# A change to a kernel

A Trainium2 kernel in Tile for eight cores. Each change is traced through the code before it is run; then its result is given, and at the end why.

## The inputs

From the reference program:

~~~python
kernel_name = 'mk_adj_preln_d2_adj_256_b15b07'
~~~

The reference program's inputs, by name, type and shape, before any split over the cores:

~~~text
x: bfloat16 [64, 256, 256]
adj: bfloat16 [64, 256, 256]
L0_gnn_w_se: bfloat16 [3, 256]
L0_gnn_b_se: bfloat16 [3]
L0_gnn_conv1_w: bfloat16 [256, 256, 1]
L0_gnn_bn1_g: bfloat16 [256]
L0_gnn_bn1_b: bfloat16 [256]
L0_gnn_bn1_m: bfloat16 [256]
L0_gnn_bn1_v: bfloat16 [256]
L0_gnn_conv2_w: bfloat16 [256, 256, 17]
L0_gnn_bn2_g: bfloat16 [256]
L0_gnn_bn2_b: bfloat16 [256]
L0_gnn_bn2_m: bfloat16 [256]
L0_gnn_bn2_v: bfloat16 [256]
L0_gnn_w_msg: bfloat16 [256, 256]
L0_gnn_b_msg: bfloat16 [256]
L0_gnn_w_ih: bfloat16 [768, 512]
L0_gnn_b_ih: bfloat16 [768]
L0_gnn_w_hh: bfloat16 [768, 256]
L0_gnn_b_hh: bfloat16 [768]
L1_gnn_weight: bfloat16 [512, 256]
L1_gnn_bias: bfloat16 [256]
~~~

## The kernel

This version passes the check below.

~~~python
import contextlib
from concourse import mybir, bass
from concourse.libnrt import PhysicalAddress, get_dma_mask_from_physical, logical_to_physical_core_id
AF = mybir.ActivationFunctionType
ALU = mybir.AluOpType
BF = mybir.dt.bfloat16
F32 = mybir.dt.float32
EPS = 1e-5
ARMS = 512
GROUPS = [list(range(8))]
O_W2, O_SL, O_IH, O_HH, O_US, O_X, O_D, O_E, O_UG, O_XC = 0, 4352, 0, 6144, 9472, 16640, 25344, 36224, 46016, 103360
def input_shard_spec():
    sh = ("core_a", "core_b", "hbm")
    return {"x": (sh, None, None), "adj": (sh, None, None), "L0_gnn_conv2_w": ("core_a", "hbm", None)}
def send_to_rank0(tc, cc, sem, dst, src):
    for arm in tc.SwitchCoreId([mybir.EngineType.Pool], n=ARMS):
        rank = arm.logical % 8
        to = logical_to_physical_core_id(arm.logical - rank, arm.node_id_4)
        pa = PhysicalAddress.from_phys(to, node_id=arm.node_id_4)
        cc.remote_dma(dst[:, rank], src, remote_sem=sem, pid=pa.pnc, routing_id=pa.rid,
                      dma_engine_mask=get_dma_mask_from_physical(arm.pa.phys, to))
        if rank == 0:
            peers = [logical_to_physical_core_id(arm.logical + r, arm.node_id_4) for r in range(8)]
            total = sum(bin(get_dma_mask_from_physical(p, to)).count("1") for p in peers)
            cc.wait_inc(sem, total, acquire=[dst])
class Stream:
    def __init__(self, gen, t0, t1, work, after=(), lag=0.0):
        self.gen, self.t0, self.t1, self.work = gen, t0, t1, work
        self.after, self.lag = after, lag
        self.spent = self.ready = 0.0
        self.end = None
    def due(self):
        return self.t0 + (self.t1 - self.t0) * self.spent / self.work
    def start(self):
        if any(a.end is None for a in self.after):
            return None
        return max([self.ready] + [a.end + self.lag for a in self.after])
def schedule(streams):
    now = 0.0
    live = list(streams)
    while live:
        starts = [(st.start(), st) for st in live]
        starts = [(t, st) for t, st in starts if t is not None]
        now = max(now, min(t for t, _ in starts))
        st = min((x for t, x in starts if t <= now), key=lambda x: x.due())
        try:
            cost, delay = next(st.gen)
            now += cost
            st.spent += cost
            st.ready = now + delay
        except StopIteration:
            st.end = max(st.ready, 0.0)
            live.remove(st)
def chain(*gs):
    for g in gs:
        yield from g
def drain(g):
    for _ in g:
        pass
def kernel(tc, ins, outs):
    nc = tc.nc
    x, adj, out = ins["x"], ins["adj"], outs[0]
    NS = 8
    NP = NS // 2
    U = 34
    L = 8 * U
    sub, add, mult = ALU.subtract, ALU.add, ALU.mult
    PE = mybir.EngineType.PE
    with contextlib.ExitStack() as stack:
        cst = stack.enter_context(tc.sbuf_pool(name="cst", bufs=1))
        wk = stack.enter_context(tc.sbuf_pool(name="wk", bufs=2))
        ps = stack.enter_context(tc.psum_pool(name="ps", bufs=1))
        ov = stack.enter_context(tc.sbuf_pool(name="ov", bufs=1))
        def mmt(name="mm"):
            return ps.tile([128, 512], F32, name=name, tag="mm", bufs=6)
        def tpt(name="tp"):
            return ps.tile([128, 1024], BF, name=name, tag="tp", bufs=2)
        idn = cst.tile([128, 128], BF, name="idn")
        mhalf = cst.tile([128, 4], F32, name="mhalf")
        x_sb = cst.tile([128, 16, 256], BF, name="x_sb")
        xr = x[:, :, :].rearrange("b (t p) d -> p (b t) d", p=128)
        ar = adj[:, :, :].rearrange("b (t p) d -> p (b t) d", p=128)
        w2 = ov.tile([128, 128, 17], BF, name="w2", offset=O_W2)
        vec = cst.tile([128, 32], BF, name="vec")
        vrow = {}
        for nm in ("bn1_v", "bn2_v", "bn1_g", "bn2_g", "bn1_m", "bn2_m", "bn1_b", "bn2_b", "b_ih", "b_hh"):
            vrow[nm] = 2 * len(vrow) if nm != "b_hh" else 22
        row = 28
        def vload(eng, nm):
            src = ins["L0_gnn_" + nm]
            n = src.shape[0] // 128
            eng.dma_start(out=vec[:, vrow[nm]:vrow[nm] + n], in_=src[:].rearrange("(r p) -> p r", p=128))
        w1 = cst.tile([128, 2, 256], BF, name="w1")
        wse = cst.tile([128, 256], BF, name="wse")
        bse = cst.tile([128, 3], BF, name="bse")
        wm = cst.tile([128, 2, 256], BF, name="wm")
        adj_sb = ov.tile([128, NP, 4, 256], BF, name="adj_sb", offset=O_XC)
        bmb = cst.tile([128, 256], BF, name="bmb")
        brow = cst.tile([128, 256], BF, name="brow")
        wih = ov.tile([128, 6, 512], BF, name="wih", offset=O_IH)
        whh = ov.tile([128, 6, 256], BF, name="whh", offset=O_HH)
        wl1 = cst.tile([128, 4, 256], BF, name="wl1")
        SLR = [ov.tile([128, 1280], BF, name="SLR%d" % h, offset=(O_SL, O_XC + 4096)[h]) for h in range(2)]
        SL = [t[:, 0:1024].rearrange("p (s t m) -> p s t m", s=4, t=2) for t in SLR]
        SR = [t[:, 1024:1280].rearrange("p (t s c) -> p t s c", t=2, s=4) for t in SLR]
        def xload(eng, a, b):
            eng.dma_start(out=x_sb[:, a:b, :], in_=xr[:, a:b, :])
        xload(nc.sync, 0, 4)
        vload(nc.scalar, "bn2_v")
        vload(nc.sync, "bn1_v")
        vload(nc.scalar, "bn2_g")
        xload(nc.sync, 4, 8)
        nc.scalar.dma_start(out=w1[:], in_=ins["L0_gnn_conv1_w"][:, :, :].rearrange("(t p) i k -> p t (i k)", p=128))
        nc.sync.dma_start(out=w2[:], in_=ins["L0_gnn_conv2_w"][:, :, :])
        vload(nc.scalar, "bn1_g")
        xload(nc.sync, 8, 16)
        for p in range(0, NP, 2):
            nc.sync.dma_start(out=adj_sb[:, p:p + 2].rearrange("p a t d -> p (a t) d"), in_=ar[:, 4 * p:4 * p + 8, :])
        nc.gpsimd.memset(idn[:], 0.0)
        nc.gpsimd.affine_select(out=idn[:], in_=idn[:], compare_op=ALU.not_equal, fill=1.0, base=0,
                                pattern=[[-1, 128]], channel_multiplier=1)
        nc.gpsimd.memset(mhalf[:], -0.5)
        nc.gpsimd.memset(wse[:], 0.0)
        nc.vector.memset(brow[:], 0.0)
        vload(nc.scalar, "b_ih")
        vload(nc.scalar, "b_hh")
        nc.scalar.dma_start(out=wse[0:3, :], in_=ins["L0_gnn_w_se"][:, :])
        for nm in ("bn1_m", "bn1_b", "bn2_m", "bn2_b"):
            vload(nc.gpsimd, nm)
        nc.scalar.dma_start(out=bse[:], in_=ins["L0_gnn_b_se"][:].unsqueeze(0).to_broadcast([128, 3]))
        nc.sync.dma_start(out=wm[:], in_=ins["L0_gnn_w_msg"][:, :].rearrange("(t p) i -> p t i", p=128))
        nc.sync.dma_start(out=bmb[:], in_=ins["L0_gnn_b_msg"][:].unsqueeze(0).to_broadcast([128, 256]))
        nc.sync.dma_start(out=brow[0:1, :], in_=ins["L1_gnn_bias"][:].unsqueeze(0))
        nc.vector.memset(SLR[0][:], 0.0)
        def late_loads():
            yield
            nc.sync.dma_start(out=wih[:], in_=ins["L0_gnn_w_ih"][:, :].rearrange("(t p) i -> p t i", p=128))
            nc.sync.dma_start(out=whh[:], in_=ins["L0_gnn_w_hh"][:, :].rearrange("(t p) i -> p t i", p=128))
            nc.sync.dma_start(out=wl1[:], in_=ins["L1_gnn_weight"][:, :].rearrange("(t p) i -> p t i", p=128))
        X = [ov.tile([128, 2, 4, L], BF, name="X%d" % h, offset=O_X + 4352 * h) for h in range(2)]
        D = ov.tile([128, 2, 10, L], BF, name="D", offset=O_D)
        E = ov.tile([128, 2, 9, L], BF, name="E", offset=O_E)
        e0 = cst.tile([128, 128], BF, name="e0")
        def diag(h):
            v = SLR[h][:, 0:1152].rearrange("p (s x) -> p s x", x=288)
            return v[:, :, 0:256].rearrange("p s (t m) -> p s t m", t=2)
        def ones(h):
            nc.gpsimd.memset(diag(h)[:, :, :, 9:11], 1.0)
            nc.gpsimd.memset(SR[h][:, :, :, 11:13], 1.0)
        def fills():
            for h in range(2):
                xv = X[h][:].rearrange("p e q (r u) -> p (e q r) u", u=U)
                nc.gpsimd.memset(xv[:, :, 0:1], 0.0)
                nc.gpsimd.memset(xv[:, :, U - 1:U], 0.0)
                if h == 0:
                    ones(0)
                yield
            nc.gpsimd.memset(e0[:], 0.0)
            nc.gpsimd.memset(e0[0:1, :], 1.0)
            yield
        P1 = tc.manual_schedule(engines={PE, mybir.EngineType.SP, mybir.EngineType.DVE, mybir.EngineType.Pool, mybir.EngineType.Activation})
        P1.__enter__()
        bnv = cst.tile([128, 4], F32, name="bnv")
        sc = cst.tile([128, 4], F32, name="sc")
        bi = cst.tile([128, 4], F32, name="bi")
        sco = cst.tile([128, 1], F32, name="sco")
        vT = cst.tile([128, 32], F32, name="vT")
        brz = cst.tile([128, 4], F32, name="brz")
        bih, bhh = vrow["b_ih"], vrow["b_hh"]
        pid = nc.vector.partition_id()
        spid = nc.sync.snap(nc.sync.partition_id())
        g8 = nc.vector.snap((pid % 4 // 2) * 8)
        ot = nc.vector.snap(pid // 4)
        def vectors():
            nc.vector.tensor_scalar(bnv[:], vec[:, 0:4], EPS, None, op0=add)
            nc.gpsimd.tensor_tensor(bnv[:], bnv[:], mhalf[:], op=ALU.pow)
            yield
            nc.vector.tensor_tensor(sc[:], bnv[:], vec[:, 4:8], op=mult)
            nc.vector.tensor_copy(sco[:], sc[:, bass.ds(ot + 2, 1)])
            yield
            nc.vector.tensor_tensor(bi[:], sc[:], vec[:, 8:12], op=mult)
            nc.vector.tensor_tensor(bi[:], vec[:, 12:16], bi[:], op=sub)
            yield
            nc.vector.tensor_copy(vT[:, bih:28], vec[:, bih:28])
            nc.vector.tensor_tensor(brz[:], vec[:, bih:bih + 4], vec[:, bhh:bhh + 4], op=add)
            yield
        US = ov.tile([128, 28, 128], BF, name="US", offset=O_US)
        CUT = (0, 3, 9, 19, 28)
        UG = [ov.tile([128, 8, 128 * (b - a)], BF, name="UG%d" % q, offset=O_UG + 2048 * a) for q, (a, b) in enumerate(zip(CUT, CUT[1:]))]
        SLOT = (16, 19, 22, 25, 9, 3, 6, 12, 0, 15)
        def cweights():
            w2c = wk.tile([128, 128, 8], BF, name="w2c", tag="gT")
            w2t = wk.tile([128, 128], BF, name="w2t", tag="pb")
            nc.vector.tensor_scalar(w2c[:], w2[:, :, bass.ds(g8, 8)], sco[:, 0:1], None, op0=mult)
            nc.vector.tensor_scalar(w2t[:], w2[:, :, 16], sco[:, 0:1], None, op0=mult)
            yield
            tp = tpt()
            for k in range(8):
                nc.tensor.transpose(tp[:, k * 128:(k + 1) * 128], w2c[:, :, k], idn[:])
            nc.scalar.activation(US[:, 16:28].rearrange("p (k x) o -> p x k o", x=3)[:, 0:2],
                                 tp[:].rearrange("p (x k o) -> p x k o", x=2, k=4), AF.Copy)
            tp = tpt()
            nc.tensor.transpose(tp[:, 0:128], w2t[:], idn[:])
            yield
            c6 = US[:, 16:28].rearrange("p (a x) o -> p a x o", x=6)
            c3 = US[:, 0:15].rearrange("p (a x) o -> p a x o", x=3)
            ctx = tc.collective(replica_groups=GROUPS, shared_outs=[u[:] for u in UG], sems=4, alternate_barrier_sems=True)
            cc = ctx.__enter__()
            def send(q):
                a, b = CUT[q], CUT[q + 1]
                cc.remote_dma_broadcast_einops(UG[q][:], US[:, a:b].rearrange("p k o -> p (k o)"),
                                               remote_sem=cc.sems[q], repeat="R p f -> S p R f")
            nc.vector.tensor_tensor(c3[:, 1:3, 0:2], US[:, 16:22].rearrange("p (a x) o -> p a x o", x=3)[:, :, 0:2],
                                    US[:, 22:28].rearrange("p (a x) o -> p a x o", x=3)[:, :, 0:2], op=add)
            nc.vector.tensor_tensor(US[:, 0:2], US[:, 3:5], US[:, 6:8], op=add)
            nc.vector.tensor_tensor(c3[:, 0:3, 2], c3[:, 0:3, 0], c3[:, 0:3, 1], op=add)
            send(0)
            yield
            send(1)
            nc.vector.tensor_copy(US[:, 15], tp[:, 0:128])
            nc.vector.tensor_tensor(c3[:, 3:5, 0:2], c6[:, :, 0:2], c6[:, :, 3:5], op=add)
            nc.vector.tensor_tensor(c3[:, 3:5, 2], c3[:, 3:5, 0], c3[:, 3:5, 1], op=add)
            t3 = US[:, 16:28].rearrange("p (a x) o -> p a x o", x=3)
            nc.vector.tensor_tensor(t3[:, :, 2], t3[:, :, 0], t3[:, :, 1], op=add)
            send(2)
            send(3)
            for q in range(4):
                cc.wait_inc(cc.sems[q], 16, acquire=[UG[q][:]])
            ctx.__exit__(None, None, None)
            yield
        def wmat(m, x, v, i, o):
            sl = SLOT[m] + x
            q = max(j for j in range(4) if CUT[j] <= sl)
            c = (sl - CUT[q]) * 128
            return UG[q][:, 4 * o + 2 * v + i, c:c + 128]
        def copy(eng, o, i):
            if eng is nc.scalar:
                nc.scalar.activation(o, i, AF.Copy)
            else:
                nc.vector.tensor_copy(o, i)
        def wtrans(dst, src, nk, no, engs):
            for k0 in range(nk):
                tp = tpt()
                for o in range(no):
                    nc.tensor.transpose(tp[:, o * 128:(o + 1) * 128], src[:, o, k0 * 128:(k0 + 1) * 128], idn[:])
                copy(engs[k0 % len(engs)], dst[:, k0, :], tp[:, 0:no * 128])
                yield 0.066 * no, 0.2
        w1T = cst.tile([128, 2, 256], BF, name="w1T")
        wmT = cst.tile([128, 2, 256], BF, name="wmT")
        wsT = cst.tile([128, 2, 4], BF, name="wsT")
        wihT = cst.tile([128, 4, 768], BF, name="wihT")
        whhT = cst.tile([128, 2, 768], BF, name="whhT")
        def ln_stats(src, t0, nt):
            g = ln_steps(src, t0, nt)
            next(g)
            return next(g)
        def ln_steps(src, t0, nt):
            st = wk.tile([128, 4, 6], F32, name="st")
            mv = wk.tile([128, 4, 2], F32, name="mv")
            rs = wk.tile([128, 4], F32, name="rs")
            for t in range(nt // 2):
                nc.vector.bn_stats(st[:, t, :], src[:, t0 + t, :])
            yield
            for t in range(nt // 2, nt):
                nc.vector.bn_stats(st[:, t, :], src[:, t0 + t, :])
            for t in range(nt):
                nc.vector.bn_aggr(mv[:, t, :], st[:, t, :])
            nc.vector.tensor_scalar(rs[:, 0:nt], mv[:, 0:nt, 1], EPS, None, op0=add)
            nc.gpsimd.tensor_tensor(rs[:, 0:nt], rs[:, 0:nt], mhalf[:, 0:nt], op=ALU.pow)
            yield mv, rs
        def ln_apply(src, dst, t0, nt, mv, rs, pool_tiles=(), act_tiles=()):
            if pool_tiles or act_tiles:
                nm = wk.tile([128, 4], F32, name="nm")
                nc.vector.scalar_tensor_tensor(nm[:, 0:nt], mv[:, 0:nt, 0], -1.0, rs[:, 0:nt], op0=mult, op1=mult)
            for t in range(nt):
                if t in pool_tiles:
                    nc.gpsimd.tensor_scalar(dst[:, t, :], src[:, t0 + t, :], rs[:, t:t + 1], nm[:, t:t + 1],
                                            op0=mult, op1=add)
                elif t in act_tiles:
                    nc.scalar.activation(dst[:, t, :], src[:, t0 + t, :], AF.Identity, scale=rs[:, t:t + 1], bias=nm[:, t:t + 1])
                else:
                    nc.vector.tensor_scalar(dst[:, t, :], src[:, t0 + t, :], mv[:, t, 0:1], rs[:, t:t + 1], op0=sub, op1=mult)
        hT = [cst.tile([128, 2, 1024], BF, name="hT%d" % h) for h in range(2)]
        def head(p):
            lg = ln_steps(x_sb, 4 * p, 4)
            next(lg)
            if p == 1:
                yield
            mv, rs = next(lg)
            yield
            xn = wk.tile([128, 4, 256], BF, name="xn", tag="f32")
            ln_apply(x_sb, xn, 4 * p, 4, mv, rs, pool_tiles=(3,), act_tiles=(2,))
            yield
            tp = tpt()
            for i in range(2):
                for t in range(4):
                    nc.tensor.transpose(tp[:, i * 512 + t * 128:i * 512 + (t + 1) * 128], xn[:, t, i * 128:(i + 1) * 128], idn[:])
            if p == 1:
                nc.vector.tensor_scalar(hT[p // 2][:, :, (p % 2) * 512:(p % 2 + 1) * 512], tp[:].rearrange("p (i n) -> p i n", i=2), 0.0, None, op0=ALU.max)
            else:
                nc.scalar.activation(hT[p // 2][:, :, (p % 2) * 512:(p % 2 + 1) * 512], tp[:].rearrange("p (i n) -> p i n", i=2), AF.Relu)
            yield 0.5, 1.3
            for o in range(2):
                acc = mmt()
                for k in range(2):
                    nc.tensor.matmul(acc[:], w1T[:, k, o * 128:(o + 1) * 128], hT[p // 2][:, k, (p % 2) * 512:(p % 2 + 1) * 512],
                                     start=(k == 0), stop=(k == 1))
                s0 = 2 * (p % 2)
                nc.scalar.activation(X[p // 2][:].rearrange("p e q (i s u) -> p (e q) i s u", i=2, s=4)[:, :, o, s0:s0 + 2, 1:33],
                                     acc[:].rearrange("p (s u r) -> p r s u", s=2, r=8), AF.Relu,
                                     bias=bi[:, o:o + 1], scale=sc[:, o:o + 1])
            yield 1.05, 1.5
        def xform(h):
            V, G = nc.vector, nc.gpsimd
            xt = X[h]
            def nx(t, a, n):
                f = t[:].rearrange("p e q n -> p (e q n)")[:, a * L + 1:(a + n) * L + 1]
                return f.rearrange("p (a n) -> p a n", a=n)
            def bc(ap, n):
                return ap.unsqueeze(1).to_broadcast([128, n, L])
            def tt(eng, o, a, b):
                eng.tensor_tensor(o, a, b, op=sub)
            def ee(eng, a, b):
                tt(eng, E[:, 0, a - 1:b - 1], D[:, 0, a:b], D[:, 1, a:b])
                n = (b - a) * L - 1
                de, do, eo = (t.rearrange("p a n -> p (a n)") for t in (D[:, 0], D[:, 1], E[:, 1]))
                tt(eng, eo[:, (a - 1) * L:(a - 1) * L + n], de[:, a * L + 1:a * L + 1 + n], do[:, a * L:a * L + n])
            tt(V, E[:, 0, 0], xt[:, 0, 3], xt[:, 1, 3])
            tt(V, E[:, 1, 0:1], nx(xt, 3, 1), xt[:, 1, 3:4])
            tt(G, D[:, :, 4], xt[:, :, 1], xt[:, :, 3])
            tt(V, D[:, :, 2], xt[:, :, 2], xt[:, :, 3])
            ee(V, 2, 3)
            yield
            tt(V, D[:, 0, 3:6:2], xt[:, 1, 0:2], bc(xt[:, 0, 3], 2))
            tt(V, D[:, 1, 3:6:2], nx(xt, 0, 2), bc(xt[:, 1, 3], 2))
            tt(G, D[:, :, 0], xt[:, :, 0], xt[:, :, 1])
            tt(G, D[:, :, 1], xt[:, :, 2], xt[:, :, 1])
            ee(V, 3, 6)
            yield
            tt(V, D[:, :, 6:8], D[:, :, 0:2], D[:, :, 2:4])
            tt(V, D[:, 0, 8:10], D[:, 1, 0:2], D[:, 0, 2:4])
            tt(V, D[:, 1, 8:10], nx(D, 0, 2), D[:, 1, 2:4])
            ee(V, 6, 10)
            yield
        adjT = cst.tile([128, NS, 2, 256], BF, name="adjT")
        xnT = [cst.tile([128, 2, 1024], BF, name="xnT%d" % h) for h in range(2)]
        SLT = cst.tile([128, NS, 2, 128], BF, name="SLT")
        SRT = cst.tile([128, 2, 256], BF, name="SRT")
        def sprep(h):
            if h == 1:
                nc.vector.memset(SLR[1][:], 0.0)
                ones(1)
                yield 0.0, 0.0
            sp = mmt("sp")
            for j in range(8):
                c = j * 128
                for k in range(2):
                    nc.tensor.matmul(sp[:, j * 4:j * 4 + 4], hT[h][:, k, c:c + 128], wsT[:, k, :],
                                     start=(j == 0 and k == 0), stop=(j == 7 and k == 1), skip_group_check=True)
            s32 = wk.tile([128, 8, 3], F32, name="s32")
            nc.vector.tensor_tensor(s32[:], sp[:, 0:32].rearrange("p (j c) -> p j c", c=4)[:, :, 0:3],
                                    bse[:].unsqueeze(1).to_broadcast([128, 8, 3]), op=add)
            hl = wk.tile([128, 8, 8], BF, name="hl")
            sq = wk.tile([128, 8, 3], F32, name="sq")
            nsq = wk.tile([128, 8], F32, name="nsq")
            nc.vector.tensor_copy(hl[:, :, 0:3], s32[:])
            nc.vector.tensor_tensor(hl[:, :, 3:6], s32[:], hl[:, :, 0:3], op=sub)
            nc.vector.tensor_tensor(sq[:], s32[:], s32[:], op=mult)
            nc.vector.tensor_reduce(nsq[:], sq[:], axis=mybir.AxisListType.X, op=add, negate=True)
            nc.vector.tensor_copy(hl[:, :, 6], nsq[:])
            nc.vector.tensor_tensor(hl[:, :, 7], nsq[:], hl[:, :, 6], op=sub)
            hv = hl[:].rearrange("p (s t) c -> p s t c", t=2)
            R = SR[h].rearrange("p t s c -> p s t c")
            Lt = diag(h)
            nc.gpsimd.tensor_copy(R[:, :, :, 0:6], hv[:, :, :, 0:6])
            nc.gpsimd.tensor_copy(R[:, :, :, 6:9], hv[:, :, :, 0:3])
            nc.gpsimd.tensor_copy(R[:, :, :, 9:11], hv[:, :, :, 6:8])
            nc.gpsimd.tensor_scalar(Lt[:, :, :, 0:3], hv[:, :, :, 0:3], 2.0, None, op0=mult)
            nc.gpsimd.tensor_scalar(Lt[:, :, :, 3:9], hv[:, :, :, 0:6], 2.0, None, op0=mult)
            nc.gpsimd.tensor_copy(Lt[:, :, :, 11:13], hv[:, :, :, 6:8])
            yield 0.45, 5.0
            tp = tpt()
            for t in range(2):
                nc.tensor.transpose(tp[:, t * 128:(t + 1) * 128], SR[h][:, t].rearrange("p s c -> p (s c)"), idn[:])
            nc.vector.tensor_copy(SRT[:, h, :], tp[:, 0:256])
            tp = tpt()
            for s in range(4):
                for t in range(2):
                    c = (s * 2 + t) * 128
                    nc.tensor.transpose(tp[:, c:c + 128], SL[h][:, s, t, :], idn[:])
            nc.vector.tensor_copy(SLT[:, 4 * h:4 * h + 4, :, :].rearrange("p s t m -> p (s t m)"), tp[:])
            yield 0.66, 1.2
        def adjt(p):
            tp = tpt()
            for s in range(2):
                for m in range(2):
                    for n in range(2):
                        c = s * 512 + m * 256 + n * 128
                        nc.tensor.transpose(tp[:, c:c + 128], adj_sb[:, p, s * 2 + n, m * 128:(m + 1) * 128], idn[:])
            copy(nc.scalar, adjT[:, 2 * p:2 * p + 2, :, :].rearrange("p s m n -> p (s m n)"), tp[:])
            yield 0.53, 1.2
        def mp(p):
            AT = wk.tile([128, 2, 2, 256], BF, name="AT", tag="gT")
            msg = wk.tile([128, 2, 2, 256], BF, name="msg", tag="h2")
            for s in range(2):
                b = 2 * p + s
                dp = mmt("dp")
                for m in range(2):
                    nc.tensor.matmul(dp[:, m * 256:(m + 1) * 256], SLT[:, b, m, :], SRT[:, b // 4, :],
                                     start=(m == 0), stop=(m == 1), skip_group_check=True)
                nc.scalar.activation(AT[:, s, :, :].rearrange("p m n -> p (m n)"), dp[:], AF.Exp)
                nc.vector.tensor_tensor(AT[:, s], AT[:, s], adjT[:, b], op=mult)
                mg = mmt("mg")
                for m in range(2):
                    o = mg[:, m * 256:(m + 1) * 256]
                    for k in range(2):
                        c = b % 4 * 256 + m * 128
                        nc.tensor.matmul(o, hT[b // 4][:, k, c:c + 128], wmT[:, k, :], start=(m == 0 and k == 0), stop=(m == 1 and k == 1),
                                         skip_group_check=True)
                nc.vector.tensor_tensor(msg[:, s], mg[:].rearrange("p (m d) -> p m d", m=2),
                                        bmb[:].unsqueeze(1).to_broadcast([128, 2, 256]), op=add)
                mf = msg[:, s].rearrange("p m d -> p (m d)")
                nc.vector.tensor_scalar(mf, mf, 0.0, None, op0=ALU.max)
                yield 0.8, 0.0 if s == 0 else 2.5
            for d in range(2):
                xp = mmt("xp")
                for s in range(2):
                    for m in range(2):
                        nc.tensor.matmul(xp[:, s * 256:(s + 1) * 256], msg[:, s, m, d * 128:(d + 1) * 128], AT[:, s, m, :],
                                         start=(s == 0 and m == 0), stop=(s == 1 and m == 1), skip_group_check=True)
                copy(nc.scalar, xnT[p // 2][:, d, (p % 2) * 512:(p % 2 + 1) * 512], xp[:])
            yield 1.05, 0.7
        xcT = [ov.tile([128, 2, 1024], BF, name="xcT%d" % h, offset=O_XC + 4096 * h) for h in range(2)]
        def conv(h):
            xv = X[h][:].rearrange("p e q (i s u) -> p e q i s u", i=2, s=4)
            dv = D[:].rearrange("p e a (i s u) -> p e a i s u", i=2, s=4)
            evv = E[:].rearrange("p e a (i s u) -> p e a i s u", i=2, s=4)
            VI = [(v, i) for v in range(2) for i in range(2)]
            def shared(m, j):
                acc = mmt()
                odd = xv[:, 1, 3] if j == 0 else dv[:, 1, j + 1]
                for o in range(2):
                    for n, (v, i) in enumerate(VI):
                        nc.tensor.matmul(acc[:, o * 128:(o + 1) * 128], wmat(m, 2, v, i, o), odd[:, i, :, v:v + 32],
                                         start=(o == 0 and n == 0), stop=(o == 1 and n == 3), skip_group_check=True)
                return acc[:, 0:256]
            def comp(m, j, tap16=False):
                acc = mmt()
                for o in range(2):
                    for e in range(2):
                        for n, (v, i) in enumerate(VI):
                            nc.tensor.matmul(acc[:, o * 256 + e * 128:o * 256 + (e + 1) * 128], wmat(m, e, v, i, o), evv[:, e, j, i, :, v:v + 32],
                                             start=(o == 0 and e == 0 and n == 0), stop=(not tap16 and o == 1 and e == 1 and n == 3),
                                             skip_group_check=True)
                    if tap16:
                        for i in range(2):
                            nc.tensor.matmul(acc[:, o * 256:(o + 1) * 256], wmat(9, 0, 0, i, o), xv[:, :, m, i, :, 2:34].rearrange("p e s u -> p e s u"),
                                             start=False, stop=(o == 1 and i == 1), skip_group_check=True)
                    if o == 0:
                        yield 0.53 + 0.26 * tap16, 0.0
                return acc
            def s2(t):
                return t.rearrange("p (o n) -> p o n", o=2)
            def small(name):
                return wk.tile([128, 256], BF, name=name, bufs=1)
            e11 = wk.tile([128, 256], F32, name="e11", bufs=1)
            nc.scalar.activation(e11[:], shared(8, 0), AF.Copy)
            p11 = yield from comp(8, 0)
            s11 = wk.tile([128, 512], F32, name="s11", tag="f32")
            for o in range(2):
                nc.scalar.activation(s11[:, o * 256:(o + 1) * 256], p11[:, o * 256:(o + 1) * 256], AF.Identity, bias=bi[:, 2 + o:3 + o])
            yield 1.1, 0.0
            z, ea = [], []
            for m, j in ((5, 1), (6, 2)):
                t = small("ea%d" % j)
                nc.vector.tensor_tensor(t[:], shared(m, j), e11[:], op=add)
                ea.append(t)
                p = yield from comp(m, j)
                t = wk.tile([128, 512], BF, name="z%d" % j, bufs=1)
                nc.vector.tensor_tensor(t[:], p[:], s11[:], op=add)
                z.append(t)
                yield 1.1, 0.0
            hv = hT[h][:].rearrange("p o (n e q) -> p o q e n", e=2, q=4)
            ws, ec = [], []
            for m, j in ((4, 3), (7, 4)):
                ed = shared(m, j)
                for k in range(2):
                    t = small("ec%d" % (2 * (j - 3) + k))
                    nc.vector.tensor_tensor(t[:], ed, ea[k][:], op=add)
                    ec.append(t)
                p = yield from comp(m, j)
                sx = wk.tile([128, 512], BF, name="sx", bufs=2)
                nc.scalar.activation(sx[:], p[:], AF.Copy)
                for k in range(2):
                    w = wk.tile([128, 512], BF, name="w", bufs=4)
                    nc.gpsimd.tensor_tensor(w[:].rearrange("p (o e n) -> p o e n", o=2, e=2), sx[:].rearrange("p (o e n) -> p o e n", o=2, e=2),
                                            hv[:, :, 2 * (j - 3) + k], op=add)
                    nc.vector.tensor_tensor(w[:], w[:], z[k][:], op=add)
                    ws.append(w)
                yield 1.1, 0.0
            for c in range(4):
                ed = shared(c, 5 + c)
                w, t = ws[c], ec[c]
                nc.vector.tensor_tensor(t[:], ed, t[:], op=add)
                wv = w[:].rearrange("p (o e n) -> p o e n", o=2, e=2)
                nc.vector.tensor_tensor(wv, wv, s2(t[:]).unsqueeze(2).to_broadcast([128, 2, 2, 128]), op=add)
                acc = yield from comp(c, 5 + c, True)
                y = wk.tile([128, 512], BF, name="y")
                nc.vector.tensor_tensor(y[:], acc[:], w[:], op=add)
                nc.scalar.activation(xcT[h][:].rearrange("p o (n e q) -> p q o e n", e=2, q=4)[:, c],
                                     y[:].rearrange("p (o e n) -> p o e n", o=2, e=2), AF.Relu)
                yield 1.33, 0.0
        every = [ov.tile([128, 8, 512], BF, name="ev%d" % b, offset=8192 * b) for b in range(NS)]
        GT = {}
        CC = {}
        def cc_of(g):
            if g not in CC:
                if g - 1 in CC:
                    CC[g - 1][0].__exit__(None, None, None)
                ctx = tc.collective(replica_groups=GROUPS, shared_outs=[e[:] for e in every[GRP[g][0]:GRP[g][1]]], sems=GRP[g][1] - GRP[g][0],
                                    alternate_barrier_sems=True)
                CC[g] = (ctx, ctx.__enter__())
            return CC[g][1]
        GRP = ((0, 2), (2, 8))
        def gates(grp):
            w = 256 * len(grp)
            h = grp[0] // 4
            N = slice(grp[0] % 4 * 256, grp[0] % 4 * 256 + w)
            hp = [(whhT, k, hT[h][:, k, N]) for k in range(2)]
            xnp_ = [(wihT, 2 + k, xnT[h][:, k, N]) for k in range(2)]
            xcp = [(wihT, k, xcT[h][:, k, N]) for k in range(2)]
            gT = wk.tile([128, 2, 512], BF, name="gT")
            for j, b in enumerate(grp):
                GT[b] = (gT, j)
            def gate(c0, parts):
                acc = mmt()
                n = len(parts)
                for j, (wt, kt, rhs) in enumerate(parts):
                    nc.tensor.matmul(acc[:, 0:w], wt[:, kt, c0:c0 + 128], rhs, start=(j == 0), stop=(j == n - 1))
                return acc[:, 0:w]
            def tmp(name, dt=BF, tag=None):
                return wk.tile([128, 512], dt, name=name, tag=tag or name)[:, 0:w]
            for o in range(2):
                pr = gate(o * 128, hp + xnp_ + xcp)
                r = tmp("r")
                nc.scalar.activation(r, pr, AF.Sigmoid, bias=brz[:, o:o + 1])
                yield 1.58 * len(grp) / 2, 0.0
                pg = gate(512 + o * 128, hp)
                q = tmp("q")
                nc.vector.scalar_tensor_tensor(q, pg, vT[:, bhh + 4 + o:bhh + 5 + o], r, op0=add, op1=mult)
                pn = gate(512 + o * 128, xnp_ + xcp)
                npre = tmp("npre", F32, "f32")
                nc.vector.tensor_tensor(npre, pn, q, op=add)
                nn = tmp("nn")
                nc.scalar.activation(nn, npre, AF.Tanh, bias=vT[:, bih + 4 + o:bih + 5 + o])
                yield 1.58 * len(grp) / 2, 0.0
                pz = gate(256 + o * 128, hp + xnp_ + xcp)
                z = tmp("z", tag="r")
                nc.scalar.activation(z, pz, AF.Sigmoid, bias=brz[:, 2 + o:3 + o])
                d = tmp("d", tag="q")
                ee = nc.gpsimd if h == 0 else nc.vector
                ee.tensor_tensor(d, hT[h][:, o, N], nn, op=sub)
                ee.tensor_tensor(d, d, z, op=mult)
                ee.tensor_tensor(gT[:, o, 0:w], d, nn, op=add)
                yield 1.58 * len(grp) / 2, 0.0 if o == 0 else 3.0 if len(grp) == 2 else 2.4
        def post(b):
            gT, j = GT[b]
            g = 0 if b < GRP[0][1] else 1
            cc = cc_of(g)
            sem = cc.sems[b - GRP[g][0]]
            tp = tpt()
            for t in range(2):
                for o in range(2):
                    nc.tensor.transpose(tp[:, t * 256 + o * 128:t * 256 + (o + 1) * 128],
                                        gT[:, o, j * 256 + t * 128:j * 256 + (t + 1) * 128], idn[:])
            x1 = wk.tile([128, 2, 256], BF, name="x1", bufs=4)
            nc.vector.tensor_tensor(x1[:], tp[:, 0:512].rearrange("p (t d) -> p t d", t=2), x_sb[:, 2 * b:2 * b + 2, :], op=add)
            xn = wk.tile([128, 2, 256], BF, name="xn2", tag="y")
            ln_apply(x1, xn, 0, 2, *ln_stats(x1, 0, 2))
            yield 0.26, 4.8
            tp = tpt()
            for i in range(2):
                for t in range(2):
                    nc.tensor.transpose(tp[:, i * 256 + t * 128:i * 256 + (t + 1) * 128], xn[:, t, i * 128:(i + 1) * 128], idn[:])
            h2 = wk.tile([128, 2, 256], BF, name="h2", bufs=2, tag="h2s")
            nc.scalar.activation(h2[:].rearrange("p i n -> p (i n)"), tp[:, 0:512], AF.Relu)
            yield 0.26, 1.0
            pp = mmt()
            for m in range(2):
                for k in range(2):
                    nc.tensor.matmul(pp[:, m * 256:(m + 1) * 256], h2[:, k, m * 128:(m + 1) * 128],
                                     wl1[:, 2 + k, :], start=(m == 0 and k == 0), stop=(m == 1 and k == 1), skip_group_check=True)
            pb = wk.tile([128, 2, 256], BF, name="pb")
            nc.scalar.activation(pb[:].rearrange("p m f -> p (m f)"), pp[:], AF.Copy)
            po = mmt()
            for n in range(2):
                o = po[:, n * 256:(n + 1) * 256]
                nc.tensor.matmul(o, e0[:], brow[:], start=(n == 0), stop=False, skip_group_check=True)
                for k in range(2):
                    nc.tensor.matmul(o, h2[:, k, n * 128:(n + 1) * 128], wl1[:, k, :], start=False, stop=False, skip_group_check=True)
            yield 1.31, 0.0
            for n in range(2):
                o = po[:, n * 256:(n + 1) * 256]
                for m in range(2):
                    nc.tensor.matmul(o, adjT[:, b, m, n * 128:(n + 1) * 128], pb[:, m, :], start=False,
                                     stop=(n == 1 and m == 1), skip_group_check=True)
            res = wk.tile([128, 512], BF, name="res", bufs=3)
            nc.vector.scalar_tensor_tensor(res[:], po[:], 0.0, x1[:].rearrange("p t d -> p (t d)"), op0=ALU.max, op1=add)
            ev = every[b]
            send_to_rank0(tc, cc, sem, ev[:], res[:])
            dst = out[:, :, :].rearrange("(r b) (t p) d -> p r b t d", r=8, p=128)[:, :, b]
            with tc.If(spid == 0):
                for t in range(2):
                    nc.sync.dma_start(out=dst[:, :, t], in_=ev[:, :, t * 256:(t + 1) * 256])
            yield 0.53, 0.0
        def wst():
            tp = tpt()
            for k in range(2):
                nc.tensor.transpose(tp[:, k * 128:(k + 1) * 128], wse[:, k * 128:(k + 1) * 128], idn[:])
            nc.vector.tensor_copy(wsT[:], tp[:, 0:256].rearrange("p (k c) -> p k c", k=2)[:, :, 0:4])
            yield 0.2, 0.4
        def xformb():
            drain(xform(1))
            yield 0.0, 0.0
        v, cw, h0, h1 = vectors(), cweights(), head(0), head(1)
        tr = wtrans(w1T, w1, 2, 2, [nc.scalar])
        tw_ = wtrans(wmT, wm, 2, 2, [nc.scalar])
        h2_, h3_ = head(2), head(3)
        fl, ws_, xf, ca, sp0 = fills(), wst(), xform(0), conv(0), sprep(0)
        next(v)
        next(h0)
        next(v)
        drain(tr)
        next(h1)
        next(h0)
        next(cw)
        next(fl)
        next(h1)
        next(h0)
        next(cw)
        next(h1)
        next(v)
        next(cw)
        next(h0)
        next(h1)
        next(cw)
        next(h1)
        drain(fl)
        drain(v)
        drain(ws_)
        next(xf)
        next(sp0)
        for _ in range(2):
            next(ca)
        drain(tw_)
        drain(chain(adjt(0), adjt(1)))
        next(xf)
        next(h2_)
        for _ in range(2):
            next(ca)
        next(sp0)
        next(h2_)
        drain(chain(adjt(2), adjt(3)))
        for _ in range(2):
            next(ca)
        next(h2_)
        next(xf)
        drain(late_loads())
        next(h3_)
        next(h3_)
        P1.__exit__(None, None, None)
        stack.enter_context(tc.manual_schedule(engines={PE}))
        S = Stream
        def pause(t):
            yield 0.0, t
        cA = S(ca, 1, 18, 13.0)
        pre = S(chain(h2_, pause(3.5), h3_), 0, 6, 3)
        m0 = S(mp(0), 0, 8, 2.65)
        m1 = S(mp(1), 2, 10, 2.65)
        preB = S(sprep(1), 6, 10, 1.1, [pre])
        xB = S(xformb(), 18, 18, 1, [pre, cA])
        m2 = S(mp(2), 16, 22, 2.65, [pre, preB])
        m3 = S(mp(3), 17, 23, 2.65, [pre, preB])
        w = S(chain(pause(12.0), wtrans(whhT, whh, 2, 6, [nc.scalar]), wtrans(wihT, wih, 4, 6, [nc.scalar])), 18, 22, 2.4)
        cB = S(conv(1), 26, 57, 18.5, [cA, xB], 6.0)
        ph2 = [cA, m0, m1, m2, m3, w]
        g0 = S(gates([0, 1]), 22, 38, 9.5, ph2, 1.5)
        g1 = S(gates([2, 3]), 40, 60, 9.5, [g0])
        p = [S(post(0), 40, 42, 2.4, [g0]), S(post(1), 42, 44, 2.4, [g0])]
        p += [S(post(2), 200, 201, 2.4, [g1, *p]), S(post(3), 202, 203, 2.4, [g1, *p])]
        g2 = S(gates([4, 5]), 86, 96, 9.5, [cB, g1, m2, m3, *p[:2]], 1.5)
        g3 = S(gates([6]), 96, 101, 4.75, [g2])
        g4 = S(gates([7]), 101, 106, 4.75, [g3])
        p += [S(post(4), 95, 98, 2.4, [g2, *p[:2]]), S(post(5), 96, 144, 2.4, [g2, *p[:2]])]
        p += [S(post(6), 98, 144, 2.4, [g3, *p[:2]])]
        p += [S(post(7), 98, 100, 2.4, [g4, *p[:2]])]
        schedule([pre, m0, m1, cA, xB, preB, m2, m3, w, cB, g0, g1, g2, g3, g4, *p])
        CC[1][0].__exit__(None, None, None)
~~~

## The check

Each version is built for the chip and then run in the instruction-level simulator with its race detector on. The run must end, and the outputs must be finite and agree with the reference within bounds. A version can fail by a data race, a semaphore race, a deadlock, NaN or inf, wrong values, a read of memory that it has not written, or a refusal by the build. The simulator fills memory that was never written with NaN and refuses most reads of bytes that still belong to an earlier tile. Tile gives a tile its slot at its first write; tiles of one tag take their slots in the order in which the code first writes them, while other ready work may be reordered; a deadlock over slots is found when the kernel is built.

## Change 1, to the kernel above

~~~diff
--- before.py
+++ after.py
@@ -558,11 +558,11 @@
                 z = tmp("z", tag="r")
                 nc.scalar.activation(z, pz, AF.Sigmoid, bias=brz[:, 2 + o:3 + o])
                 d = tmp("d", tag="q")
-                ee = nc.gpsimd if h == 0 else nc.vector
+                ee = nc.gpsimd if grp[0] == 0 else nc.vector
                 ee.tensor_tensor(d, hT[h][:, o, N], nn, op=sub)
                 ee.tensor_tensor(d, d, z, op=mult)
                 ee.tensor_tensor(gT[:, o, 0:w], d, nn, op=add)
-                yield 1.58 * len(grp) / 2, 0.0 if o == 0 else 3.0 if len(grp) == 2 else 2.4
+                yield 1.58 * len(grp) / 2, 0.0 if o == 0 else 6.0 if grp[0] == 0 else 3.0 if len(grp) == 2 else 2.4
         def post(b):
             gT, j = GT[b]
             g = 0 if b < GRP[0][1] else 1
@@ -688,7 +688,7 @@
         g1 = S(gates([2, 3]), 40, 60, 9.5, [g0])
         p = [S(post(0), 40, 42, 2.4, [g0]), S(post(1), 42, 44, 2.4, [g0])]
         p += [S(post(2), 200, 201, 2.4, [g1, *p]), S(post(3), 202, 203, 2.4, [g1, *p])]
-        g2 = S(gates([4, 5]), 86, 96, 9.5, [cB, g1, m2, m3, *p[:2]], 1.5)
+        g2 = S(gates([4, 5]), 86, 96, 9.5, [cB, g1, m2, m3, *p[:2]], -2.5)
         g3 = S(gates([6]), 96, 101, 4.75, [g2])
         g4 = S(gates([7]), 101, 106, 4.75, [g3])
         p += [S(post(4), 95, 98, 2.4, [g2, *p[:2]]), S(post(5), 96, 144, 2.4, [g2, *p[:2]])]
~~~

### Trace

1. The diff, in order. Hunk 1a: `ee` becomes Pool only for `grp[0] == 0`, so gates([2, 3]) does its `d` and `gT` ops on the Vector engine (SBUF tags "q", "r", "nn", "gT"). Hunk 1b: the final yield delay of gates([0, 1]) goes from 3.0 to 6.0. Hunk 2: g2's lag goes from 1.5 to -2.5. The last two alter only the order in which the streams' steps are written.

2. Is the engine move legal? `ee.tensor_tensor(d, hT[h][:, o, N], nn, op=sub)` has bf16 SBUF operands on 128 partitions, and gates([4, 5]) already runs it on Vector. Tile derives the waits. This closes.

3. Can a negative lag let g2 run before its inputs exist? `start()` returns None while any `a.end is None`, and `end` is set only at StopIteration. So g2 is still written after cB, g1, m2, m3, post(0) and post(1). This closes.

4. What order results? PE is under `manual_schedule(engines={PE})`, so the written order is the PE order. Roughly: w pauses 12.0 and ends near 42, g0 starts near 44 and ends its work near 53; cB finishes near 57; g0 ends at 59.3. Then g1, post(0) and post(1) interleave, g1's last step ends near 73.5 and, with delay 3.0, g1.end is 76.5. Every other predecessor is done by then. If cB were last instead, the next step would be the same, since post(2) has due 200 and yields to cB.

5. At 76.5, formerly g2 started at 78.0, and post(2) and post(3) wrote their first step in the gap. Now g2's start is 74.0, already past. `key=lambda x: x.due()` compares 86 with 200 and 202, so g2 runs six steps of 1.58 without a gap, to 85.98.

6. Does g3's gT deadlock? gT tiles of tag "gT" rotate over 2 slots; g3 takes g1's slot, freed by the first transposes of post(2) and post(3). g2's final delay of 3.0 leaves PE idle from 85.98, so those steps are written there, to 86.5, ready again near 91.0 and 91.3. They precede g3. This closes.

7. Next stretch: g2 ends at 88.98. post(4) (due 95) takes 0.26, g3 (96) 0.79, post(5) (96) 0.26, then g3's other five steps to 94.24. post(4) is ready at 94.04 and writes step two to 94.5. post(5) is ready only at 95.09, so post(2) and post(3) write step two, to 95.02. Then post(5) writes step two at 95.09. post(4) runs steps three and four from 95.5 to 97.34.

8. Then g3 stops (due 101), post(6) (due 98) writes step one to 97.6, and g4 (101 to 106) runs to 102.34. post(5), due about 106.4, then writes step three, and post(6), due about 103, writes step two. Step three of post(2), due above 200, is still unwritten.

9. Tag "h2s": `h2 = wk.tile([128, 2, 256], BF, name="h2", bufs=2, tag="h2s")`. First writes in order are post(4), post(2), post(3), post(5). post(3) takes post(4)'s slot, which step three of post(4) frees in time. post(5) takes post(2)'s slot, whose last readers are the `pp` and `po` matmuls in step three of post(2). On PE, step three of post(5) reads its h2 and stands before those matmuls. So PE waits for ScalarE's h2 write, which waits for a PE instruction later in the same fixed order.

10. A second place: `x1 = wk.tile([128, 2, 256], BF, name="x1", bufs=4)`. The six later posts come in order 2, 3, 4, 5, 6, 7, so post(6) takes post(2)'s slot, held until `res` of post(2). Step two of post(6) transposes xn made from x1, again before post(2)'s last matmuls. The same cycle arises there.

11. Is the times' precision decisive? Small shifts matter little: post(2) runs only when no other stream is ready, and between 95.5 and 103.65 one always is. Formerly post(2) and post(3) were ready during g2's 3.0 delay and got their third steps written before post(5)'s.

12. The collective order is unaffected: post(0) and post(1) still finish before group 1 opens. The forecast is a slot deadlock found when the kernel is built, certain under this written order.

Verdict before the run: it deadlocks (chance of passing: 8 in 100).

### Result

The version deadlocked.

~~~text
concourse.bass_interp.DeadlockException: Deadlock detected!
Tile xn2_2933 (needed by I-2943, InstTensorScalarPtr from kernel.py::282) is waiting for a slot of tag 'y' of pool 'wk' (bufs=2); all of that tag's slots are held by xn2_2895, xn2_2914.
If the tiles on a line above must be live at the same time, raise bufs= for their tag or give some of them another tag.
Core 0, ins I-2972, InstTensorScalarPtr from kernel.py::282 deadlocked waiting for instruction I-2943, InstTensorScalarPtr from kernel.py::282 to start in instruction I-2972
Core 0, ins I-2973, InstTensorScalarPtr from kernel.py::282 deadlocked waiting for instruction I-2943, InstTensorScalarPtr from kernel.py::282 to start in instruction I-2973
Core 0, ins I-3038, InstMatmult from kernel.py::584 deadlocked waiting for instruction I-2943, InstTensorScalarPtr from kernel.py::282 to complete in instruction I-3038
Core 0, ins I-3039, InstMatmult from kernel.py::584 deadlocked waiting for instruction I-2944, InstTensorScalarPtr from kernel.py::282 to complete in instruction I-3039
Core 0, ins I-3039, InstMatmult from kernel.py::584 deadlocked waiting for instruction I-3038, InstMatmult from kernel.py::584 to start in instruction I-3039
Core 0, ins I-3040, InstMatmult from kernel.py::584 deadlocked waiting for instruction I-3038, InstMatmult from kernel.py::584 to start in instruction I-3040
Core 0, ins I-3041, InstMatmult from kernel.py::584 
~~~

## Trying a fix

Tag 'y' has two slots, held by xn2_2895 and xn2_2914, and xn2_2933 waits. In step 7's written order these are likely the tiles of post(2), post(3) and post(4), though the numbers alone do not name the posts. I-3038 and I-3039 (PE) wait for the xn2 writes I-2943 and I-2944. They are likely the step-two transposes of post(4), written at 94.04, while post(2)'s step two, which frees the slot, starts only at 94.5. PE keeps that order. Lag -2.5 let g2 overtake posts 2 and 3, whose dues of 200 and 202 kept them behind. The message is cut at I-3041. One repair is to write their freeing steps before later posts. Dues of 87 do this for 'y', 'h2s' and 'x1' together, adding no SBUF and keeping the lag.

~~~diff
--- before.py
+++ after.py
@@ -688,5 +688,5 @@
         g1 = S(gates([2, 3]), 40, 60, 9.5, [g0])
         p = [S(post(0), 40, 42, 2.4, [g0]), S(post(1), 42, 44, 2.4, [g0])]
-        p += [S(post(2), 200, 201, 2.4, [g1, *p]), S(post(3), 202, 203, 2.4, [g1, *p])]
+        p += [S(post(2), 87, 88, 2.4, [g1, *p]), S(post(3), 87, 88, 2.4, [g1, *p])]
         g2 = S(gates([4, 5]), 86, 96, 9.5, [cB, g1, m2, m3, *p[:2]], -2.5)
         g3 = S(gates([6]), 96, 101, 4.75, [g2])
~~~

g2 still starts first at 76.5. By the cost arithmetic, posts 2 and 3 write step one at 78.08, step two from 83.34 and end by 89.12, before post(4) opens near 93.7. Posts 4 to 7 then find freed 'y', 'h2s' and 'x1' slots, and g4 finds g2's gT slot freed. Group 1 opens after cB, whose due never exceeds 57. The remaining risk is a slot cycle through "mm" or an overlap that the first deadlock hid; it seems small. Chance of passing: 86 in 100.

The patched version passed the check.

The run confirms the cure for the check; it was not run on a chip. "written at 94.04" is loose: post(4) is ready then, but g3 runs to 94.24. Under 'x1' there was no cycle to cure, since post(6) could take post(4)'s freed slot. The price is g2's unbroken six steps, with its last now ending at 90.70. Raising `bufs=` for xn2's tag alone would leave the "h2s" cycle. Neither the engine move nor the 6.0 delay was tested alone.

## Why change 1 failed

The rule is slot reuse under one tag: `xn = wk.tile([128, 2, 256], BF, name="xn2", tag="y")` has two slots, and a post writes xn in step one and transposes it in step two. The third post's step two may therefore not precede both earlier ones on PE. In the passing kernel, step one of post(2) and post(3) came in the 1.5 gap after g1. Their step two came in g2's final delay, before post(4) began.

On a chip. The build stops while the instructions are being ordered, so no program exists and nothing reaches a chip.

The trace in hindsight. The schedule was reached, the reported tag was not. Steps 5 to 7 decided it: they place step one of post(2), post(3) and post(4) side by side, and post(4)'s step two before post(2)'s, which already closes the cycle on tag "y". That tag was never checked. Steps 9 and 10 followed "h2s" and x1 instead. The "h2s" cycle follows from the same order but comes later, and no message shows it. Step 10 does not hold: a tile may take any free slot of its tag, and post(4)'s step four stands before post(6)'s step one, so post(6) need not wait for post(2). In the patched version post(2) and post(3) write their third steps before g2's last step by the same count, so the "h2s" cycle does not remain either. The 78.0 in step 5 is not g2's former start: it keeps g0's new delay of 6.0. With the old 3.0, g0 ends before cB by step 4's count and g1 follows without a wait, so g2 started earlier. The 1.5 gap after g1 was there all the same. The absolute clock was rough, but the order it gave was enough.

To carry over. When a lag or due time reorders streams on a hand-ordered engine, list for every rotating tag the order of first writes against the order of last reads on that engine, including tags shared under another name such as "y".
